# A change to a kernel

A Trainium2 kernel in raw Bass. Each change is traced through the code before it is run; then its result is given, and at the end why.

## The inputs

The reference program's inputs, by name, type and shape:

~~~text
x: float32 [16, 128, 256]
ctx_512: float32 [16, 128, 64]
L0_attn_conv_w: float32 [8192, 1, 4]
L0_attn_w_qkv: float32 [256, 8192]
L0_attn_w_z: float32 [256, 4096]
L0_attn_w_b: float32 [256, 32]
L0_attn_w_a: float32 [256, 32]
L0_attn_w_out: float32 [4096, 256]
L0_attn_dt_bias: float32 [32]
L0_attn_A_log: float32 [32]
L0_attn_norm_w: float32 [128]
L0_ffn_Wr: float32 [256, 7]
L0_ffn_br: float32 [7]
L0_ffn_gate_bias: float32 [7]
L0_ffn_Wup: float32 [7, 256, 256]
L0_ffn_bup: float32 [7, 256]
L0_ffn_Wgate: float32 [7, 256, 256]
L0_ffn_bgate: float32 [7, 256]
L0_ffn_Wdown: float32 [7, 256, 256]
L0_ffn_bdown: float32 [7, 256]
L0_ffn_Wsu: float32 [256, 256]
L0_ffn_bsu: float32 [256]
L0_ffn_Wsg: float32 [256, 256]
L0_ffn_bsg: float32 [256]
L0_ffn_Wsd: float32 [256, 256]
L0_ffn_bsd: float32 [256]
~~~

## The kernel

This version passes the check below. Parts that the changes do not touch are left out, as marked.

~~~python
import concourse.bass as bass
from concourse import mybir
from contextlib import ExitStack
# ... lines 4 to 12 stand in the diff
C_ONE, C_NW, C_M2, C_MQ, C_M1, C_PH, C_MH = 0, 1, 2, 3, 7, 9, 13
C_NK, C_R2, C_SK, C_NQ, C_SS, C_RR, C_XS = 24, 212, 144, 48, 96, 112, 128
C_DT, C_AL = 144, 176
W_KQ, W_V, W_Z = 0, 512, 1024
Q_BUP, Q_BGT, Q_WR, Q_BR, Q_GB, Q_W8, Q_MK = 0, 16, 32, 48, 56, 64, 72
Q_ST, Q_AG, Q_RS = 96, 192, 224
# ... lines 19 to 25 stand in the diff
cst xt_ps x_raw x_hi x_lo ba_ps ab pos e_ab u_ab ln_u inv_u a_exp sp gcum gcum_sb hj gt_ps gt_sb
hi_kq lo_kq hi_v lo_v hi_z lo_z wo_scaled
kq_proj kq_tap3 kq_conv kq_silu sq nq_mm nq_row nq_tr nq nk r2 rk sk kq_mm bp
dec dec_exp inv
zeros u1 u1_sb t64 t64_sb tt64 tt64_sb u2 u2_sb tt128 tt128_sb
z_mm z_silu v_proj v_tap3 v_conv v_silu v_tr vv d_mm delta o_mm og ss xs rr on on_tr on_T out_mm y_add
# ... lines 32 to 50 left out
def mixed_steps(first, ramp, last, order):
    for b in range(B + 5):
        e0 = 2 * (b - 5)
        for step in (order if b >= RAMP else last if b == RAMP - 1 else ramp if b else first).split():
            kind, i = step[0], int(step[-1]) if step[-1].isdigit() else 0
            back = 2 if kind == "Z" else kind in "SWVETXA"
# ... lines 57 to 92 left out
def decoder_layer(nc, x, ctx_kv, conv_w, w_qkv, w_z, w_b, w_a, w_out, dt_bias, a_log, norm_w,
# ... lines 94 to 101 left out
    with st:
        width = {}
        def sb(name, *dims):
            n = 1
            for d in dims:
                n *= d
            t = st.enter_context(nc.sbuf_tensor(name, [128, n], f32))
            width[name] = n
            return t
        def at(t, off, dims, p0=0, pn=128):
            w = width[t.name]
            return bass.AP(t, p0 * w + off, [[w, pn]] + [list(d) for d in dims])
# ... lines 114 to 116 left out
        def ps(i, off=0, dims=((1, 512),), p0=0, pn=128):
            return at(PS[i], off, dims, p0, pn)
        sem = {k: st.enter_context(nc.semaphore("s_" + k)) for k in SEMS}
        sem_e = [st.enter_context(nc.semaphore(f"s_ld_e{e8}")) for e8 in range(4)]
# ... lines 121 to 125 left out
        scratch = nc.dram_tensor("decay_rows", [HV, B, S], f32).ap()
        x_scr = nc.dram_tensor("x_blocks", [2, 4, 32, 32, 32], f32).ap()
# ... lines 128 to 134 stand in the diff
        WO = sb("WO", 2, 256)
        EB = sb("EB", 3, 2, 4, 128)
        A1 = sb("A1", 2, 4, 128)
        A2 = sb("A2", 2, 4, 128)
        Q2 = sb("Q2", 2, 4, 128)
        SZ = sb("SZ", 2, 4, 2, 128)
        DL = sb("DL", 8, 128)
        X = sb("X", 32, 32)
        TI = sb("TI", 32, 32)
        TM = sb("TM", 1024)
        UT = sb("UT", 256)
# ... lines 146 to 149 left out
        SM = sb("SM", 244)
        PICK = sb("PICK", 63)
        NQR = sb("NQR", 128)
        RK = sb("RK", 32)
        def sbr(name, n, dt=f32r, stack=st):
            t = stack.enter_context(nc.sbuf_tensor(name, [128, n], dt))
            width[name] = n
            return t
        with ExitStack() as first:
            BP = sbr("BP", SLOTS * 2048, f32, stack=first)
            XH, XL = sbr("XH", 4096, stack=first), sbr("XL", 4096, stack=first)
# ... lines 161 to 169 stand in the diff
        def x_part(i):
            return (i % 2) * 2048 + (i // 2) * 512
        full = [[1, 1024]]
        idn = at(IDN, 0, [[1, 128]])
        one = at(SM, C_ONE, [[1, 1]])
        pr8 = range(8)
# ... lines 176 to 182 stand in the diff
            return at(BP, (n % SLOTS) * 2048 + off, dims, p0, pn)
        def on_buf(k):
# ... lines 185 to 194 stand in the diff
            return at(X2, (g % 2) * 2048 + 1024 + off, [[1, n]])
        def u_buf(idx, off, n):
            return at((DL, A2)[idx % 2], off, [[1, n]])
        def u_hi(idx, off, n):
            return at(UW, (idx % 2) * 2048 + off, [[1, n]])
        def u_lo(idx, off, n):
            return at(UW, (idx % 2) * 2048 + 1024 + off, [[1, n]])
        def s_buf(idx, off, n):
            return at(SZ, (idx % 2) * 1024 + off, [[1, n]])
        def we(idx, part, off, n):
            return at(WE, (idx % 4) * 2048 + part * 512 + off, [[1, n]])
        def w_down(idx, off, n):
            return at(EB, 2048 + (idx % 2) * 512 + off, [[1, n]])
        with nc.Block() as block:
            @block.sync
            def _(sp):
# ... lines 211 to 245 left out
                def store_x(n):
# ... lines 247 to 250 left out
                    for c in range(4):
                        sp.dma_start(x_scr[j % 2, c, 8 * g:8 * g + 8].rearrange("i s t -> s i t"),
                                     slot(n, 32 * c, [[256, 8], [1, 32]], 32 * c, 32)).then_inc(sem["st_x"], 16)
                def load_x(j):
                    sp.wait_ge(sem["st_x"], 256 * (j + 1))
                    if j:
                        sp.wait_ge(sem["inv"], INV_OPS * j)
                    sp.dma_start(at(X, 0, full), x_scr[j % 2].rearrange("c i s t -> (c i) (s t)")).then_inc(sem["ld_xb"], 16)
                def store_t(j):
                    sp.wait_ge(sem["inv"], INV_OPS * (j + 1))
                    if j >= 2:
                        sp.wait_ge(sem["ld_tt"], 256 * (j - 1))
                    sp.dma_start(tt_scr[j % 2].rearrange("c i s t -> (c i) (s t)"), at(TI, 0, full)).then_inc(sem["st_t"], 16)
                    sp.wait_ge(sem["tn"], j + 1)
                    if j >= 2:
                        sp.wait_ge(sem["ld_ta"], 192 * (j - 1))
                    sp.dma_start(tn_scr[j % 2].rearrange("c i s t -> (c i) (s t)"), at(TM, 0, full)).then_inc(sem["st_tn"], 16)
                def load_ta(m):
                    j, g = divmod(m, 4)
# ... lines 270 to 276 stand in the diff
                def load_tt(m):
# ... lines 278 to 289 stand in the diff
                    if n >= 3:
                        sp.wait_ge(sem["bp"], 4 * (n - 3) + 4)
# ... lines 292 to 295 left out
                                     ).then_inc(ld_rows[n % 3], 16)
                def load_raw(e8):
# ... lines 298 to 306 stand in the diff
                    sp.dma_start(hl_scr[e8], halves(e8, 0, 2048)).then_inc(st_hl[e8 % 2], 16)
                load_kq(0)
# ... lines 309 to 320 left out
                sp.wait_ge(st_rows[1], 128)
                load_rows(2)
# ... lines 323 to 329 stand in the diff
                        load_x(n // 4 - 1)
                    if 0 <= m < NSTEP and m % 4 == 1 and m // 4 + 1 < HK:
                        load_z(m // 4 + 1)
                    if n % 4 == 1 and n // 4 + 1 < HK:
# ... lines 334 to 349 stand in the diff
                        store_halves(e8)
                        if e8 + 2 < 8:
                            load_raw(e8 + 2)
                    if m == NSTEP - 4:
                        sp.wait_ge(sem["st_t"], 16 * HK)
                        sp.wait_ge(sem["st_tn"], 16 * HK)
                        sp.wait_ge(sem["kq_mm"], 2 * NSTEP)
# ... lines 357 to 369 left out
                sp.wait_ge(sem["o_mm"], 2 * NSTEP)
                for j in range(2):
                    sp.wait_ge(st_hl[j], 64)
                for idx in range(32):
                    e8 = idx % 8
# ... lines 375 to 380 left out
                    sp.dma_start(at(WE, (idx % 4) * 2048, [[1, 2048]]).bitcast(f32), hl_scr[e8]).then_inc(sem_e[idx % 4], 16)
                    if idx >= 2:
                        sp.wait_ge(sem["down"], 2 * (idx - 2) + 2)
                    sp.dma_start(w_down(idx, 0, 512).rearrange("p (k n) -> p k n", k=2),
                                 (wsd if e8 == 7 else wdown[e8]).rearrange("(k p) n -> p k n", p=128)).then_inc(ld_down[idx % 2], 16)
# ... lines 386 to 390 left out
            def _(pool):
# ... lines 392 to 396 left out
                def split_lo(name, off, j):
                    pool.wait_ge(sem["hi_" + name], j + 1)
                    pool.tensor_tensor(at(WL, off, [[1, 512]]), at(WR, off, [[1, 512]]), at(WH, off, [[1, 512]]).bitcast(f32),
                                       ALU.subtract).then_inc(sem["lo_" + name], 1)
# ... lines 401 to 423 left out
                def block_keys(b):
                    pool.wait_ge(sem["x1_T"], 2 * b + 2)
                    if b >= 2:
                        pool.wait_ge(sem["score"], max(N_SCORE[b - 2, i] for i in pr8))
                    elif b == 0:
                        pool.wait_ge(sem["d_mm"], 2 * NSTEP)
# ... lines 430 to 447 left out
                def split_raw_lo(e8):
                    for part in range(2):
                        pool.wait_ge(sem["raw_hi"], 2 * e8 + part + 1)
                        pool.tensor_tensor(halves(e8, part * 1024 + 512, 512).bitcast(f32r), raw(e8, part * 512, 512),
                                           halves(e8, part * 1024, 512), ALU.subtract).then_inc(sem["raw_lo"], 1)
                split_lo("kq", W_KQ, 0)
                decay(0)
                for n in range(NT):
                    m, k = n - LAG3, n - LAG4
                    vn = m + 1
                    s1, s3, sv = n < NSTEP, 0 <= m < NSTEP, 0 <= vn < NSTEP
                    if n % 4 == 3 and EARLY <= n and n + 1 < NSTEP:
                        split_lo("kq", W_KQ, n // 4 + 1)
                    for e8 in SPLITS.get(n, ()):
                        split_raw_lo(e8)
                    if sv and vn % 4 == 3 and vn + 1 < NSTEP:
                        split_lo("v", W_V, vn // 4 + 1)
                    if s3 and m % 4 == 3 and m + 1 < NSTEP:
# ... lines 466 to 473 stand in the diff
                        if n:
                            pool.wait_ge(sem["nq_mm"], n)
                        pool.tensor_tensor(at(Q2, 0, full), at(buf, 0, full), at(buf, 0, full), ALU.mult).then_inc(sem["sq"], 1)
                    if 0 < k < NSTEP and k % 4 == 0:
                        scale_wo(k // 4)
                    if EARLY - 1 <= n and n + 2 < NSTEP:
                        decay(n + 2)
                    if n == 5:
                        split_lo("v", W_V, 0)
                        split_lo("z", W_Z, 0)
# ... lines 484 to 509 left out
                    if m == NSTEP - 2:
# ... lines 511 to 513 left out
                        pool.wait_ge(sem["kq_mm"], 2 * NSTEP)
# ... lines 515 to 528 left out
                for kind, a, i in POOL_STEPS:
# ... lines 530 to 533 left out
                    elif kind == "r0":
                        for kt in range(2):
# ... lines 536 to 538 left out
                            elif a:
                                pool.wait_ge(sem["o_mm"], 2 * NSTEP)
# ... lines 541 to 558 left out
            def _(act):
                def split_hi(name, off, j):
                    act.wait_ge(sem["ld_" + name], (32 if name == "kq" else 16) * (j + 1))
                    if j and name == "kq":
                        act.wait_ge(sem["kq_proj"], 8 * j)
                    if j and name == "v":
                        act.wait_ge(sem["v_proj"], 8 * j)
                    if j and name == "z":
# ... lines 567 to 573 stand in the diff
                    if n == 0:
                        act.wait_ge(sem["ld_small"], 96)
                    for i, tile in enumerate((HK + n // 4, n // 4)):
                        act.wait_ge(sem["kq_proj"], 2 * n + 1 + i)
                        act.activation(at(kq_buf(n), i * 512, [[1, 512]]), ps(i), ACT.Copy,
                                       scale=at(CW, tile * 4 + 3, [[1, 1]])).then_inc(sem["kq_tap3"], 1)
                def decay_exp(n):
                    act.wait_ge(sem["dec"], 2 * n + 2)
                    act.activation(at(EB, (n % 3) * 1024, full), at(EB, (n % 3) * 1024, full), ACT.Exp).then_inc(sem["dec_exp"], 1)
# ... lines 583 to 588 stand in the diff
                def on_T(k, i):
                    act.wait_ge(sem["on_tr"], 2 * k + 1 + i)
                    act.wait_ge(sem["o_mm"], 2 * k + 2)
                    act.activation(at(on_buf(k), i * 512, [[1, 512]]), ps(4 + i), ACT.Copy).then_inc(sem["on_T"], 1)
                def z_silu(m, i):
                    if i == 0 and m >= 2:
                        act.wait_ge(sem["on_tr"], 2 * (m - 2) + 2)
# ... lines 596 to 605 left out
                def x1_T(b):
                    act.wait_ge(sem["x1_tr"], b + 1)
                    if b >= 2:
                        act.wait_ge(sem["score"], max(N_SCORE[b - 2, i] for i in pr8))
                    if b == 0:
                        act.wait_ge(sem["inv"], INV_OPS * HK)
                    act.activation(at(X, (b % 2) * 256, [[1, 256]]), ps(t_bank(b), 0, [[1, 256]]), ACT.Copy,
# ... lines 613 to 615 left out
                    act.activation(at(X, 512 + (b % 2) * 256, [[1, 256]]), ps(t_bank(b), 256, [[1, 256]]), ACT.Copy).then_inc(sem["x1_T"], 1)
                def split_raw_hi(e8):
                    act.wait_ge(ld_raw[e8 % 2], 32 * (e8 // 2 + 1))
# ... lines 619 to 630 stand in the diff
                    act.activation(at(XH, x_part(i), [[1, 512]]), at(BP, x_part(i), [[1, 512]]), ACT.Copy).then_inc(sem["x_hi"], 1)
                    if i == 3:
                        split_hi("kq", W_KQ, 0)
# ... lines 634 to 644 left out
                for h in range(2):
                    act.wait_ge(sem["ln_u"], h + 1)
# ... lines 647 to 658 stand in the diff
                    if s3 and m:
                        squares(m - 1, 1)
# ... lines 661 to 673 stand in the diff
                        z_silu(m, 0)
                    if s3:
# ... lines 676 to 689 stand in the diff
                        v_tap3(vn, 1)
                    if n == 5:
                        split_hi("v", W_V, 0)
# ... lines 693 to 702 stand in the diff
                        split_hi("z", W_Z, m // 4 + 1)
                    for e8 in SPLITS.get(n, ()):
                        split_raw_hi(e8)
                    if n == 0:
                        decay_exp(0)
                    if n < EARLY:
# ... lines 709 to 726 stand in the diff
                    if s3:
                        if s4:
                            act.wait_ge(sem["out_mm"], 2 * k + 2 if m < NSTEP - 1 else 2 * k)
                        for i in range(2):
                            act.wait_ge(sem["d_mm"], 2 * m + 1 + i)
                            act.activation(at(DL, i * 512, [[1, 512]]), ps(4 + i), ACT.Copy).then_inc(sem["delta"], 1)
                    if EARLY <= n and n + 1 < NSTEP:
                        kq_tap3(n + 1)
                    if sv:
                        act.wait_ge(sem["sk"], vn // 4 + 1)
                        if m >= 0:
                            act.wait_ge(sem["d_mm"], 2 * m + 2)
                        for b in range(4):
                            act.wait_ge(sem["v_tr"], 2 * vn + 1 + b // 2)
                            act.activation(at(VV, b * 256, [[1, 256]]), ps(4 + b // 2, (b % 2) * 256, [[1, 256]]), ACT.Copy,
                                           scale=at(SM, C_SK + (vn % 8) * 4 + b, [[1, 1]])).then_inc(sem["vv"], 1)
                    if s3:
                        act.wait_ge(sem["o_mm"], 2 * m + 2)
                        squares(m, 0)
                    if m == NSTEP - 1:
# ... lines 747 to 753 stand in the diff
                for kind, a, i in ACT_STEPS:
# ... lines 755 to 765 left out
                    elif kind == "w" and i % 2:
# ... lines 767 to 769 left out
                        act.activation(at(WT, i * 512, [[1, 512]]), ps(w_bank(a, i)), ACT.Copy).then_inc(sem["wt_act"], 1)
                    elif kind == "n":
                        x1_T(a)
                    elif kind == "r0":
                        for kt in range(2):
# ... lines 775 to 778 left out
                            act.activation(at(Q2, kt * 512, [[1, 512]]), ps(2 + kt), ACT.Copy).then_inc(sem["x2_T"], 1)
                            if a >= 2:
                                act.wait_ge(sem["up"], 16 * (a - 1))
                            act.activation(x2_hi(a, kt * 512, 512), ps(2 + kt), ACT.Copy).then_inc(sem["x2_hi"], 1)
# ... lines 783 to 785 left out
                    elif kind == "r3":
# ... lines 787 to 789 left out
                        act.activation(at(U2, 0, [[1, 512]], 0, 8), ps(2, 0, [[1, 512]], 0, 8), ACT.Copy).then_inc(sem["p_T"], 1)
# ... lines 791 to 806 left out
            def _(dve):
# ... lines 808 to 820 left out
                inv = sem["inv"]
                def inverse(j):
# ... lines 823 to 826 left out
                    dve.tensor_copy(at(TI, 0, [[33, 32]]), at(RK, 0, [[1, 32]])).then_inc(inv, 1)
                    dve.scalar_tensor_tensor(at(TI, 1, [[66, 16]]), at(X, 1, [[66, 16]]), -1.0, at(RK, 0, [[2, 16]]), ALU.mult,
                                             ALU.mult).then_inc(inv, 1)
                    done = INV_OPS * j + 2
                    yield 200
                    dve.wait_ge(inv, done)
                    dve.tensor_tensor(at(TI, 1, [[66, 16]]), at(TI, 1, [[66, 16]]), at(RK, 1, [[2, 16]]), ALU.mult).then_inc(inv, 1)
# ... lines 834 to 837 left out
                    for s in (2, 4, 8):
                        nb, blk = 16 // s, 66 * s
                        mid = ([s * s, nb * s], [1, s], [s, s])
                        for it in range(min(nb, s)):
                            if nb <= s:
                                o, xo, to = it * s ** 3, it * blk + s, it * blk
                                dims = ([[s * s, s], [s, s], [1, s]], [[0, s], [32, s], [1, s]], [[32, s], [1, s], [0, s]])
                            else:
                                o, xo, to = it * s * s, s, it * 32
                                dims = ([[s ** 3, nb], [s, s], [1, s]], [[blk, nb], [32, s], [1, s]], [[blk, nb], [1, s], [0, s]])
# ... lines 848 to 852 left out
                        dve.tensor_reduce(at(UT, 0, [[1, nb * s * s]]), at(TM, 0, mid), AX.X, ALU.add,
                                          negate=False).then_inc(inv, 1)
                        done += 1
                        yield 100 + nb * s * s * s
                        for it in range(min(nb, s)):
                            if nb <= s:
                                o, xo, to = it * s ** 3, it * blk + s * 33, it * s * s
                                dims = ([[s * s, s], [s, s], [1, s]], [[0, s], [32, s], [1, s]], [[s, s], [1, s], [0, s]])
                            else:
                                o, xo, to = it * s * s, s * 33, it * s
                                dims = ([[s ** 3, nb], [s, s], [1, s]], [[blk, nb], [32, s], [1, s]], [[s * s, nb], [1, s], [0, s]])
                            dve.wait_ge(inv, done)
                            dve.tensor_tensor(at(TM, o, dims[0]), at(TI, xo, dims[1]), at(UT, to, dims[2]), ALU.mult).then_inc(inv, 1)
                            done += 1
                            yield 100 + nb * s * s * s // min(nb, s)
                        dve.wait_ge(inv, done)
                        dve.tensor_reduce(at(TI, s, [[blk, nb], [32, s], [1, s]]), at(TM, 0, mid),
                                          AX.X, ALU.add, negate=True).then_inc(inv, 1)
                        done += 1
                        yield 100 + nb * s * s * s
                    for q4 in range(4):
                        k0, kn = 4 * q4, 16 - 4 * q4
                        dve.wait_ge(inv, done)
                        dve.tensor_tensor(at(TM, 0, [[16 * kn, 4], [16, kn], [1, 16]]), at(X, k0 * 32 + 16, [[0, 4], [32, kn], [1, 16]]),
                                          at(TI, k0 * 32 + k0, [[32, 4], [1, kn], [0, 16]]), ALU.mult).then_inc(inv, 1)
                        done += 1
                        yield 100 + 64 * kn
                        dve.wait_ge(inv, done)
                        dve.tensor_reduce(at(UT, k0, [[1, 4], [16, 16]]), at(TM, 0, [[16 * kn, 4], [1, 16], [16, kn]]), AX.X,
                                          ALU.add).then_inc(inv, 1)
                        done += 1
                        yield 100 + 64 * kn
                    for q4 in range(4):
                        i0, kn = 4 * q4, 4 * q4 + 4
                        dve.wait_ge(inv, done)
                        dve.tensor_tensor(at(TM, 0, [[16 * kn, 4], [16, kn], [1, 16]]),
                                          at(TI, 16 * 32 + 16 + i0, [[1, 4], [32, kn], [0, 16]]),
                                          at(UT, 0, [[0, 4], [16, kn], [1, 16]]), ALU.mult).then_inc(inv, 1)
                        done += 1
                        yield 100 + 64 * kn
                        dve.wait_ge(inv, done)
                        dve.tensor_reduce(at(TI, 16 + i0, [[1, 4], [32, 16]]), at(TM, 0, [[16 * kn, 4], [1, 16], [16, kn]]), AX.X,
                                          ALU.add, negate=True).then_inc(inv, 1)
# ... lines 896 to 907 left out
                def norm_x1(g):
                    dve.wait_ge(sem["y_add"], 2 * (NSTEP - 4 + g) + 2)
                    if g == 0:
                        dve.wait_ge(sem["kq_mm"], 2 * NSTEP)
# ... lines 912 to 932 left out
                def norm_apply(b, aggr, rs, done, power):
# ... lines 934 to 940 stand in the diff
                    dve.wait_ge(sem["xt_ps"], i + 1)
                    dve.tensor_copy(at(BP, x_part(i), [[1, 512]]), ps(x_part(i) // 512)).then_inc(sem["x_raw"], 1)
                def x_low(i):
                    dve.wait_ge(sem["x_hi"], i + 1)
                    dve.tensor_tensor(at(XL, x_part(i), [[1, 512]]), at(BP, x_part(i), [[1, 512]]),
# ... lines 946 to 962 left out
                spl = sem["sp"]
# ... lines 964 to 993 left out
                def products(n, h):
                    dve.wait_ge(sem["dec_exp"], n + 1)
                    if n >= SLOTS:
                        dve.wait_ge(sem["o_mm"], 2 * (n - SLOTS) + 2)
                    dve.wait_ge(sem["kq_mm"], 2 * n + 1 + h)
# ... lines 999 to 1009 left out
                def gate(m, i):
                    dve.wait_ge(sem["z_silu"], 2 * m + 1 + i)
                    dve.wait_ge(sem["o_mm"], 2 * m + 1 + i)
# ... lines 1013 to 1037 left out
                for n in range(NT):
                    m, k = n - LAG3, n - LAG4
                    vn = m + 1
                    s1, s3, s4, sv = n < NSTEP, 0 <= m < NSTEP, 0 <= k < NSTEP, 0 <= vn < NSTEP
# ... lines 1042 to 1112 left out
                for kind, a, i in DVE_STEPS:
# ... lines 1114 to 1200 left out
                    elif kind == "d":
                        g, e8 = divmod(a, 8)
# ... lines 1203 to 1221 left out
            def _(pe):
# ... lines 1223 to 1232 left out
                def kq_proj(n):
# ... lines 1234 to 1239 left out
                    vn = n - 1 - LAG3 + 1
# ... lines 1241 to 1249 left out
                    pe.wait_ge(sem["sq"], n + 1)
# ... lines 1251 to 1294 left out
                    pe.wait_ge(sem["sp"], 6 * h + 6)
# ... lines 1296 to 1312 left out
                def v_proj(n, i):
                    if n % 4 == 0 and i == 0:
                        pe.wait_ge(sem["lo_v"], n // 4 + 1)
                    if n + LAG3 - 1 < NSTEP:
                        pe.wait_ge(sem["kq_conv"], 6 * (n + LAG3 - 1) + 5 + i)
                    else:
                        pe.wait_ge(sem["v_conv"], 6 * (n - 1) + 5 + i)
                    proj(i, W_V + 128 * i, n % 4).then_inc(sem["v_proj"], 1)
                def on_tr(k, i):
                    if i == 0:
                        pe.wait_ge(sem["on"], k + 1)
                    if k + 1 < NSTEP:
                        pe.wait_ge(sem["z_silu"], 2 * (k + 1) + 1 + i)
                    else:
                        pe.wait_ge(sem["delta"], 2 * NSTEP)
                    for j in range(4):
                        t = pe.transpose(ps(4 + i, j * 128, [[1, 128]]), at(SZ, (k % 2) * 1024 + (4 * i + j) * 128, [[1, 128]]), idn)
                    t.then_inc(sem["on_tr"], 1)
                def out_proj(k, i):
# ... lines 1332 to 1334 left out
                    if k + 2 >= NSTEP:
                        pe.wait_ge(sem["og"], 2 * NSTEP - i)
# ... lines 1337 to 1343 stand in the diff
                        for v in range(2):
                            t = pe.matmul(ps(7 - i, b * 256, [[1, 256]]), at(on_buf(k), (4 * i + 2 * b + v) * 128, [[1, 128]]),
                                          at(WO, v * 256, [[1, 256]]), start=(v == 0), stop=(v == 1))
# ... lines 1347 to 1353 stand in the diff
                    if m:
                        pe.wait_ge(sem["on_T"], 2 * (m - 1) + 1 + i)
                    else:
                        pe.wait_ge(sem["z_silu"], 2 * m + 1 + i)
# ... lines 1358 to 1376 stand in the diff
                                      start=True, stop=True)
                    t.then_inc(sem["o_mm"], 1)
                decay_sums(0)
                for n in range(NT):
                    m, k = n - LAG3, n - LAG4
                    vn = m + 1
# ... lines 1383 to 1396 stand in the diff
                        kq_proj(n + 1)
                    if 1 <= n <= NSTEP:
# ... lines 1399 to 1435 stand in the diff
                        for b in range(4):
# ... lines 1437 to 1442 left out
                            t = pe.matmul(ps(2 + b // 2, (b % 2) * 256, [[1, 256]]), at(buf, b * 128, [[1, 128]]),
# ... lines 1444 to 1466 stand in the diff
                        out_proj(k, 1)
# ... lines 1468 to 1471 left out
                    if n >= EARLY:
                        kq_proj(n + 1)
                    if sv:
                        pe.wait_ge(sem["v_silu"], vn + 1)
# ... lines 1476 to 1495 left out
                for kind, a, i in PE_STEPS:
# ... lines 1497 to 1572 left out
                    elif kind == "u":
                        g, e8 = divmod(a, 8)
# ... lines 1575 to 1605 left out
def kernel(**inputs):
    import numpy as _np
# ... lines 1608 to 1614 stand in the diff
        arrays[f"in_{name}_dram"] = a
# ... lines 1616 to 1620 left out
~~~

## The check

Each version is built for the chip and then run in the instruction-level simulator with its race detector on. The run must end, and the outputs must be finite and agree with the reference within bounds. A version can fail by a data race, a semaphore race, a deadlock, NaN or inf, wrong values, a read of memory that it has not written, or a refusal by the build. The simulator fills memory that was never written with NaN and refuses most reads of bytes that still belong to an earlier tile.

## Change 1, to the kernel above

~~~diff
--- before.py
+++ after.py
@@ -4,9 +4,9 @@
 B, S, H = 16, 128, 256
 HV, HK = 32, 16
 NSTEP = 4 * HK
-LAG3, LAG4 = 8, 9
-EARLY = 7
-SLOTS = 9
+LAG3, LAG4 = 9, 10
+EARLY = 8
+SLOTS = 10
 RING = 12
 NT = NSTEP + LAG4
 NEG = -1.0e30
@@ -19,7 +19,7 @@
 Q_MX, Q_RC, Q_XO = 256, 288, 320
 Q_G, Q_BG, Q_F1, Q_F2, Q_T, Q_S, Q_P = 576, 608, 640, 672, 704, 736, 768
 Q_ST2, Q_AG2, Q_RS2 = 832, 844, 848
-SPLITS = {NSTEP + 3: (0,), NSTEP + 4: (1, 2), NSTEP + 5: (3, 4), NSTEP + 6: (5, 6), NSTEP + 7: (7,)}
+SPLITS = {NSTEP + 4: (0,), NSTEP + 5: (1, 2), NSTEP + 6: (3, 4), NSTEP + 7: (5, 6), NSTEP + 8: (7,)}
 INV_OPS = 41
 SEMS = """ld_x ld_small ld_kq ld_v ld_z ld_wo ld_rows0 ld_rows1 ld_rows2 ld_ctx ld_c st_rows0 st_rows1 st_out
 ld_d0 ld_d1 ld_raw0 ld_raw1 raw_hi raw_lo st_hl0 st_hl1 st_x ld_xb st_t st_tn ld_tt ld_ta tn
@@ -128,7 +128,7 @@
         tt_scr = nc.dram_tensor("tt_blocks", [2, 4, 32, 32, 32], f32).ap()
         tn_scr = nc.dram_tensor("tn_blocks", [2, 4, 32, 32, 32], f32).ap()
         Y = sb("Y", B, H)
-        TTF = sb("TTF", 8, 128)
+        TTF = sb("TTF", 2, 8, 128)
         TA = sb("TA", 8, 64)
         U1 = sb("U1", 8, 32)
         U2 = sb("U2", 8, 64)
@@ -161,9 +161,8 @@
             WH, WL = sbr("WH", 1536, stack=first), sbr("WL", 1536, stack=first)
             WR = sbr("WR", 1536, f32, stack=first)
             VV = sbr("VV", 1024, f32, stack=first)
-        X2 = sbr("X2", 4096)
+        X2, UW, WE = sbr("X2", 4096), sbr("UW", 4096), sbr("WE", 8192)
         CX = sb("CX", 4096)
-        WE, UW = sbr("WE", 8192), sbr("UW", 4096)
         KB = sb("KB", 16, 128)
         SC = sb("SC", 32, 128)
         WT = sb("WT", 32, 128)
@@ -176,7 +175,7 @@
         def q(off, dims, p0=0, pn=128):
             return at(A1, off, dims, p0, pn)
         def kq_buf(n):
-            return A2 if n < 6 and n % 2 else A1
+            return A2 if n < 8 and n % 2 else A1
         def z_half(m, i):
             return at(SZ, (m % 2) * 1024 + i * 512, [[1, 512]])
         def slot(n, off, dims, p0=0, pn=128):
@@ -185,10 +184,12 @@
             return A2 if k == NSTEP - 2 else DL
         def y_row(b):
             return at(Y, b * 256, [[1, 256]])
+        def tt(u, off, dims, p0=0, pn=128):
+            return at(TTF, (u % 2) * 1024 + off, dims, p0, pn)
         def raw(e8, off=0, n=1024):
-            return at(BP, 2048 + 1024 * (e8 % 2) + off, [[1, n]])
+            return at(BP, 2048 * 4 + 1024 * (e8 % 2) + off, [[1, n]])
         def halves(e8, off, n):
-            return at(BP, 2048 * (4 + e8 % 2) + off, [[1, n]])
+            return at(BP, 2048 * (5 + e8 % 2) + off, [[1, n]])
         def x2_hi(g, off, n):
             return at(X2, (g % 2) * 2048 + off, [[1, n]])
         def x2_lo(g, off, n):
@@ -270,7 +271,7 @@
                     if g == 0:
                         sp.wait_ge(sem["st_tn"], 16 * (j + 1))
                     if m:
-                        sp.wait_ge(sem["u2"], 2 * m)
+                        sp.wait_ge(sem["u2"], m)
                     for c, off in enumerate((0, 32, 0)):
                         sp.dma_start(at(TA, off, [[64, 8], [1, 32]], 32 * c, 32),
                                      tn_scr[j % 2, c, 8 * g:8 * g + 8].rearrange("i s t -> s i t")).then_inc(sem["ld_ta"], 16)
@@ -278,12 +279,12 @@
                     j, g = divmod(m, 4)
                     if g == 0:
                         sp.wait_ge(sem["st_t"], 16 * (j + 1))
-                    if m:
-                        sp.wait_ge(sem["d_mm"], 2 * m)
+                    if m >= 2:
+                        sp.wait_ge(sem["d_mm"], 2 * (m - 2) + 2)
                     else:
                         sp.wait_ge(sem["zeros"], 1)
                     for c in range(4):
-                        sp.dma_start(at(TTF, 32 * c, [[128, 8], [1, 32]], 32 * c, 32),
+                        sp.dma_start(tt(m, 32 * c, [[128, 8], [1, 32]], 32 * c, 32),
                                      tt_scr[j % 2, c, 8 * g:8 * g + 8].rearrange("i s t -> s i t")).then_inc(sem["ld_tt"], 16)
                 def load_rows(n):
                     hk, g = divmod(n, 4)
@@ -298,9 +299,9 @@
                     if e8 >= 2:
                         sp.wait_ge(sem["raw_lo"], 2 * (e8 - 2) + 2)
                     else:
-                        sp.wait_ge(sem["o_mm"], 2 * (NSTEP - 9) + 2)
+                        sp.wait_ge(sem["o_mm"], 2 * (NSTEP - 10) + 2)
                     for part, w in enumerate((wsu, wsg) if e8 == 7 else (wup[e8], wgate[e8])):
-                        sp.dma_start(at(BP, 2048 + 1024 * (e8 % 2) + part * 512, [[256, 2], [1, 256]]),
+                        sp.dma_start(at(BP, 2048 * 4 + 1024 * (e8 % 2) + part * 512, [[256, 2], [1, 256]]),
                                      w.rearrange("(k p) n -> p k n", p=128)).then_inc(ld_raw[e8 % 2], 16)
                 def store_halves(e8):
                     sp.wait_ge(sem["raw_lo"], 2 * e8 + 2)
@@ -323,7 +324,7 @@
                 load_wo(0)
                 for n in range(NT):
                     m, k = n - LAG3, n - LAG4
-                    vn = m + 1
+                    vn, wn = m + 1, m + 2
                     if 0 < k < NSTEP and k % 4 == 0:
                         load_wo(k // 4)
                     if n % 4 == 0 and 4 <= n <= NSTEP:
@@ -334,16 +335,16 @@
                         load_kq(n // 4 + 1)
                     if 0 <= vn < NSTEP and vn % 4 == 1 and vn // 4 + 1 < HK:
                         load_v(vn // 4 + 1)
-                    if 0 <= vn < NSTEP and vn % 4 == 0:
-                        store_t(vn // 4)
-                    if 0 <= vn < NSTEP:
-                        load_ta(vn)
-                        load_tt(vn)
+                    if 0 <= wn < NSTEP and wn % 4 == 0:
+                        store_t(wn // 4)
+                    if 0 <= wn < NSTEP:
+                        load_ta(wn)
+                        load_tt(wn)
                     if n < NSTEP:
                         store_x(n)
                     if n + 3 < NSTEP:
                         load_rows(n + 3)
-                    if n == NSTEP + 1:
+                    if n == NSTEP + 2:
                         load_raw(0)
                         load_raw(1)
                     for e8 in SPLITS.get(n, ()):
@@ -466,8 +467,8 @@
                         split_lo("z", W_Z, m // 4 + 1)
                     if n < EARLY:
                         decay(n + 1)
-                        if n == 2:
-                            split_lo("kq", W_KQ, 1)
+                        if n in (2, 6):
+                            split_lo("kq", W_KQ, n // 4 + 1)
                     if s1:
                         buf = kq_buf(n)
                         pool.wait_ge(sem["kq_silu"], n + 1)
@@ -567,7 +568,7 @@
                         act.wait_ge(sem["z_mm"], 8 * j)
                     act.activation(at(WH, off, [[1, 512]]), at(WR, off, [[1, 512]]), ACT.Copy).then_inc(sem["hi_" + name], 1)
                 def kq_tap3(n):
-                    back = n - 2 if n < 6 else n - 1
+                    back = n - 2 if n <= 8 else n - 1
                     if back >= 0:
                         act.wait_ge(sem["kq_mm"], 2 * back + 2)
                         act.wait_ge(sem["sq"], back + 1)
@@ -583,6 +584,9 @@
                 def v_tap3(n, i):
                     if n:
                         act.wait_ge(sem["v_tr"], 2 * n)
+                    elif i == 0:
+                        act.wait_ge(sem["kq_mm"], 2 * 7 + 2)
+                        act.wait_ge(sem["sq"], 7 + 1)
                     act.wait_ge(sem["v_proj"], 2 * n + 1 + i)
                     act.activation(at(A2, i * 512, [[1, 512]]), ps(i), ACT.Copy,
                                    scale=at(CW, (32 + 2 * (n // 4) + i) * 4 + 3, [[1, 1]])).then_inc(sem["v_tap3"], 1)
@@ -619,12 +623,14 @@
                     if e8 >= 2:
                         act.wait_ge(st_hl[e8 % 2], 16 * (e8 // 2))
                     else:
-                        act.wait_ge(sem["o_mm"], 2 * (NSTEP - 6 + e8) + 2)
+                        act.wait_ge(sem["o_mm"], 2 * (NSTEP - 9 + e8) + 2)
                     for part in range(2):
                         act.activation(halves(e8, part * 1024, 512).bitcast(f32r), raw(e8, part * 512, 512), ACT.Copy).then_inc(sem["raw_hi"], 1)
-                def u2_copy(m, i):
-                    act.wait_ge(sem["u2"], 2 * m + 1 + i)
-                    act.activation(at(U2, i * 256, [[1, 256]], 64, 64), ps(7, i * 256, [[1, 256]], 64, 64), ACT.Copy,
+                def u2_copy(n):
+                    act.wait_ge(sem["u2"], n + 1)
+                    if n:
+                        act.wait_ge(sem["tt128"], n)
+                    act.activation(at(U2, 0, [[1, 512]], 64, 64), ps(7, 0, [[1, 512]], 64, 64), ACT.Copy,
                                    scale=-1.0).then_inc(sem["u2_sb"], 1)
                 for i in range(8):
                     act.wait_ge(sem["x_raw"], i + 1)
@@ -647,12 +653,12 @@
                     act.activation(at(DL, h * 512, [[1, 512]]), at(X, h * 512, [[1, 512]]), ACT.Exp, scale=-1.0).then_inc(sem["inv_u"], 1)
                 for n in range(NT):
                     m, k = n - LAG3, n - LAG4
-                    vn = m + 1
+                    vn, wn = m + 1, m + 2
                     s1, s3, s4, sv = n < NSTEP, 0 <= m < NSTEP, 0 <= k < NSTEP, 0 <= vn < NSTEP
                     if n % 4 == 3 and EARLY <= n and n + 1 < NSTEP:
                         split_hi("kq", W_KQ, n // 4 + 1)
-                    if s3:
-                        act.wait_ge(sem["u1"], m + 1)
+                    if sv:
+                        act.wait_ge(sem["u1"], vn + 1)
                         for i in range(2):
                             act.activation(at(U1, 0, [[1, 256]], 32 + 64 * i, 32), ps(6 + i, 0, [[1, 256]], 32 + 64 * i, 32), ACT.Copy,
                                            scale=-1.0).then_inc(sem["u1_sb"], 1)
@@ -661,13 +667,13 @@
                     if s1:
                         act.wait_ge(sem["kq_conv"], 6 * n + 6)
                         act.activation(at(kq_buf(n), 0, full), at(kq_buf(n), 0, full), ACT.Silu).then_inc(sem["kq_silu"], 1)
-                    if s3:
-                        act.wait_ge(sem["tt64"], m + 1)
+                    if sv:
+                        act.wait_ge(sem["tt64"], vn + 1)
                         for i in range(2):
-                            act.activation(at(TTF, 32 + 64 * i, [[128, 8], [1, 32]], 64 * i, 32),
+                            act.activation(tt(vn, 32 + 64 * i, [[128, 8], [1, 32]], 64 * i, 32),
                                            ps(6 + i, 0, [[32, 8], [1, 32]], 64 * i, 32), ACT.Copy).then_inc(sem["tt64_sb"], 1)
-                    if s3:
-                        act.wait_ge(sem["t64"], m + 1)
+                    if sv:
+                        act.wait_ge(sem["t64"], vn + 1)
                         act.activation(at(TA, 0, [[64, 8], [1, 32]], 32, 32), ps(6, 256, [[1, 256]], 32, 32),
                                        ACT.Copy).then_inc(sem["t64_sb"], 1)
                     if s3:
@@ -676,14 +682,12 @@
                         z_silu(m, 1)
                     if s1 and sv and vn % 4 == 3:
                         split_hi("v", W_V, vn // 4 + 1)
-                    if s3 and not s1:
-                        u2_copy(m, 0)
                     if sv:
                         v_tap3(vn, 0)
                     if n < EARLY:
                         kq_tap3(n + 1)
-                        if n == 2:
-                            split_hi("kq", W_KQ, 1)
+                        if n in (2, 6):
+                            split_hi("kq", W_KQ, n // 4 + 1)
                     if s1 and s3 and m % 4 == 3:
                         split_hi("z", W_Z, m // 4 + 1)
                     if sv:
@@ -693,10 +697,12 @@
                         split_hi("z", W_Z, 0)
                     if m == NSTEP - 1:
                         x1_T(0)
-                    if s3 and s1:
-                        u2_copy(m, 0)
+                    if sv:
+                        u2_copy(vn)
                     if s3:
-                        u2_copy(m, 1)
+                        act.wait_ge(sem["tt128"], m + 1)
+                        act.activation(tt(m, 64, [[128, 8], [1, 64]], 0, 64), ps(6, 0, [[64, 8], [1, 64]], 0, 64),
+                                       ACT.Copy).then_inc(sem["tt128_sb"], 1)
                     if not s1 and sv and vn % 4 == 3 and vn + 1 < NSTEP:
                         split_hi("v", W_V, vn // 4 + 1)
                     if not s1 and s3 and m % 4 == 3 and m + 1 < NSTEP:
@@ -709,18 +715,15 @@
                         decay_exp(n + 1)
                     if s4 and k < NSTEP - 1:
                         on_T(k, 0)
-                    if sv and vn % 4 == 0:
-                        act.wait_ge(sem["inv"], INV_OPS * (vn // 4 + 1))
+                    if 0 <= wn < NSTEP and wn % 4 == 0:
+                        act.wait_ge(sem["inv"], INV_OPS * (wn // 4 + 1))
                         act.activation(at(TM, 0, [[1, 32], [32, 32]]), at(TI, 0, [[32, 32], [1, 32]]), ACT.Copy).then_inc(sem["tn"], 1)
                     if s4 and k < NSTEP - 1:
                         on_T(k, 1)
-                    if s3:
-                        act.wait_ge(sem["tt128"], m + 1)
-                        act.activation(at(TTF, 64, [[128, 8], [1, 64]], 0, 64), ps(6, 0, [[64, 8], [1, 64]], 0, 64),
-                                       ACT.Copy).then_inc(sem["tt128_sb"], 1)
-                    if EARLY <= n and n % 2 and n + 1 < NSTEP:
+                    if EARLY <= n and n % 2 == 0 and n + 1 < NSTEP:
                         decay_exp(n + 1)
-                        decay_exp(n + 2)
+                        if n + 2 < NSTEP:
+                            decay_exp(n + 2)
                     if sv:
                         act.wait_ge(sem["v_conv"], 6 * vn + 6)
                         act.activation(at(A2, 0, full), at(A2, 0, full), ACT.Silu).then_inc(sem["v_silu"], 1)
@@ -747,7 +750,7 @@
                         squares(m, 1)
                     if m in (NSTEP - 3, NSTEP - 2):
                         act.wait_ge(sem["ld_ctx"], 16)
-                        act.wait_ge(sem["o_mm"], 2 * (NSTEP - 7) + 2)
+                        act.wait_ge(sem["o_mm"], 2 * (NSTEP - 5) + 2)
                         for g in range(2 * (m - NSTEP + 3), 2 * (m - NSTEP + 3) + 2):
                             act.activation(at(CX, 8 * g, [[32, 128], [1, 8]]), at(TI, 0, [[8, 128], [1, 8]]),
                                            ACT.Copy).then_inc(sem["ctx_rep"], 1)
@@ -934,7 +937,7 @@
                     dve.wait_ge(power, b + 1)
                     dve.tensor_scalar(y_row(b), y_row(b), q(aggr, [[1, 1]]), q(rs, [[1, 1]]), ALU.subtract,
                                       ALU.mult).then_inc(done, 1)
-                dve.memset(at(TTF, 0, full), 0.0)
+                dve.memset(at(TTF, 0, [[1, 2048]]), 0.0)
                 dve.memset(at(TA, 0, [[1, 512]]), 0.0).then_inc(sem["zeros"], 1)
                 dve.memset(at(TI, 0, full), 0.0).then_inc(sem["zeros"], 1)
                 for i in range(8):
@@ -1337,7 +1340,7 @@
                         if k + 1 == NSTEP:
                             pe.wait_ge(sem["y_add"], 2 * (k - 1) + 1 + i)
                     elif i == 0:
-                        pe.wait_ge(sem["u2_sb"], 2 * (k + 1) + 2)
+                        pe.wait_ge(sem["u2_sb"], k + 3)
                     else:
                         pe.wait_ge(sem["tt128_sb"], k + 2)
                     for b in range(2):
@@ -1347,7 +1350,10 @@
                     t.then_inc(sem["out_mm"], 1)
                 def tt128(m, pr):
                     return pe.matmul(ps(6, pr * 64, [[1, 64]], 0, 64), at(U2, pr * 64, [[1, 64]], 64, 64),
-                                     at(TTF, pr * 128 + 64, [[1, 64]], 64, 64), start=True, stop=True)
+                                     tt(m, pr * 128 + 64, [[1, 64]], 64, 64), start=True, stop=True)
+                def u2(n, pr):
+                    return pe.matmul(ps(7, pr * 64, [[1, 64]], 64, 64), slot(n, pr * 256 + 64, [[1, 64]], 0, 64),
+                                     at(TA, pr * 64, [[1, 64]], 0, 64), start=True, stop=True)
                 def deltas(m, i):
                     if i == 0:
                         pe.wait_ge(sem["tt128_sb"], m + 1)
@@ -1358,19 +1364,17 @@
                     pe.wait_ge(sem["vv"], 4 * m + 2 + 2 * i)
                     for j in range(4):
                         pr = 4 * i + j
-                        t = pe.matmul(ps(4 + i, j * 128, [[1, 128]]), at(TTF, pr * 128, [[1, 128]]), at(VV, pr * 128, [[1, 128]]),
+                        t = pe.matmul(ps(4 + i, j * 128, [[1, 128]]), tt(m, pr * 128, [[1, 128]]), at(VV, pr * 128, [[1, 128]]),
                                       start=True, stop=True)
                     t.then_inc(sem["d_mm"], 1)
                 def outputs(m, i):
                     pe.wait_ge(sem["delta"], 2 * m + 1 + i)
-                    if m == NSTEP - 1 and i:
-                        pe.wait_ge(sem["u2_sb"], 2 * m + 2)
-                    elif m == NSTEP - 1:
+                    if m == NSTEP - 1 and i == 0:
                         pe.wait_ge(sem["tt128_sb"], m + 1)
-                    elif m:
+                    elif 0 < m < NSTEP - 1:
                         pe.wait_ge(sem["y_add"], 2 * (m - 1) + 2 - i)
-                    elif i:
-                        pe.wait_ge(sem["u2_sb"], m + 1)
+                    elif m == 0 and i:
+                        pe.wait_ge(sem["u2_sb"], m + 2)
                     for j in range(4):
                         pr = 4 * i + j
                         t = pe.matmul(ps(6 + i, j * 128, [[1, 128]]), slot(m, pr * 256 + 128, [[1, 128]]), at(DL, pr * 128, [[1, 128]]),
@@ -1383,14 +1387,14 @@
                     s1, s3, s4, sv = n < NSTEP, 0 <= m < NSTEP, 0 <= k < NSTEP, 0 <= vn < NSTEP
                     if s3:
                         z_proj(m, 0)
-                    if s3:
-                        pe.wait_ge(sem["ld_ta"], 48 * (m + 1))
-                        if m:
+                    if sv:
+                        pe.wait_ge(sem["ld_ta"], 48 * (vn + 1))
+                        if m >= 1:
                             pe.wait_ge(sem["og"], 2 * m)
                         for pr in pr8:
                             for i in range(2):
                                 r0 = 64 * i
-                                t = pe.matmul(ps(6 + i, pr * 32, [[1, 32]], r0 + 32, 32), slot(m, pr * 256 + r0 + 32, [[1, 32]], r0, 32),
+                                t = pe.matmul(ps(6 + i, pr * 32, [[1, 32]], r0 + 32, 32), slot(vn, pr * 256 + r0 + 32, [[1, 32]], r0, 32),
                                               at(TA, pr * 64, [[1, 32]], r0, 32), start=True, stop=True)
                         t.then_inc(sem["u1"], 1)
                     if n < EARLY:
@@ -1399,37 +1403,44 @@
                         norms(n - 1)
                     if s3:
                         z_proj(m, 1)
-                    if s3:
-                        pe.wait_ge(sem["ld_tt"], 64 * (m + 1))
-                        pe.wait_ge(sem["u1_sb"], 2 * m + 2)
+                    if sv:
+                        pe.wait_ge(sem["ld_tt"], 64 * (vn + 1))
+                        pe.wait_ge(sem["u1_sb"], 2 * vn + 2)
                         for pr in pr8:
-                            t = pe.matmul(ps(6, 256 + pr * 32, [[1, 32]], 32, 32), at(TTF, pr * 128 + 32, [[1, 32]], 32, 32),
+                            t = pe.matmul(ps(6, 256 + pr * 32, [[1, 32]], 32, 32), tt(vn, pr * 128 + 32, [[1, 32]], 32, 32),
                                           at(U1, pr * 32, [[1, 32]], 32, 32), start=True, stop=True)
                         t.then_inc(sem["t64"], 1)
-                    if s3:
                         for pr in pr8:
                             for i in range(2):
                                 r0 = 32 + 64 * i
                                 t = pe.matmul(ps(6 + i, pr * 32, [[1, 32]], 64 * i, 32), at(U1, pr * 32, [[1, 32]], r0, 32),
-                                              at(TTF, pr * 128 + r0, [[1, 32]], r0, 32), start=True, stop=True)
+                                              tt(vn, pr * 128 + r0, [[1, 32]], r0, 32), start=True, stop=True)
                         t.then_inc(sem["tt64"], 1)
-                    if sv:
                         v_proj(vn, 0)
                     if n % 4 == 0 and 4 <= n <= NSTEP:
                         norms_tr(n // 4 - 1)
-                    if sv and s1:
+                    if sv:
                         v_proj(vn, 1)
                     if m == NSTEP - 1:
                         x1_tr(0)
+                    if sv:
+                        pe.wait_ge(sem["t64_sb"], vn + 1)
+                        pe.wait_ge(sem["tt64_sb"], 2 * vn + 2)
                     if s3:
-                        pe.wait_ge(sem["t64_sb"], m + 1)
-                        pe.wait_ge(sem["tt64_sb"], 2 * m + 2)
-                        for pr in range(4):
-                            t = pe.matmul(ps(7, pr * 64, [[1, 64]], 64, 64), slot(m, pr * 256 + 64, [[1, 64]], 0, 64),
-                                          at(TA, pr * 64, [[1, 64]], 0, 64), start=True, stop=True)
-                        t.then_inc(sem["u2"], 1)
-                    if sv and not s1:
-                        v_proj(vn, 1)
+                        pe.wait_ge(sem["u2_sb"], m + 1)
+                    for pr in pr8:
+                        if s3:
+                            t = tt128(m, pr)
+                            if pr == 7:
+                                t.then_inc(sem["tt128"], 1)
+                        if sv:
+                            t = u2(vn, pr)
+                            if pr == 7:
+                                t.then_inc(sem["u2"], 1)
+                    if s4 and k < NSTEP - 1:
+                        on_tr(k, 0)
+                    if s4 and k < NSTEP - 1:
+                        on_tr(k, 1)
                     if s1:
                         buf = kq_buf(n)
                         pe.wait_ge(sem["kq_silu"], n + 1)
@@ -1444,23 +1455,6 @@
                                           at(buf, b * 128, [[512, 2], [1, 128]]), start=True, stop=True)
                             if b % 2:
                                 t.then_inc(sem["kq_mm"], 1)
-                    if s3:
-                        pe.wait_ge(sem["u2_sb"], 2 * m + 1)
-                        for pr in range(4):
-                            t = pe.matmul(ps(7, (4 + pr) * 64, [[1, 64]], 64, 64), slot(m, (4 + pr) * 256 + 64, [[1, 64]], 0, 64),
-                                          at(TA, (4 + pr) * 64, [[1, 64]], 0, 64), start=True, stop=True)
-                            if pr == 3:
-                                t.then_inc(sem["u2"], 1)
-                            tt128(m, pr)
-                    if s4 and k < NSTEP - 1:
-                        on_tr(k, 0)
-                    if s4 and k < NSTEP - 1:
-                        on_tr(k, 1)
-                    if s3:
-                        pe.wait_ge(sem["u2_sb"], 2 * m + 2)
-                        for pr in range(4, 8):
-                            t = tt128(m, pr)
-                        t.then_inc(sem["tt128"], 1)
                     if s4 and k < NSTEP - 2:
                         out_proj(k, 0)
                     if s4 and k < NSTEP - 2:
@@ -1608,7 +1602,7 @@
     import concourse.bacc as _bacc
     from concourse import mybir as _mybir
     from concourse.bass_utils import run_bass_kernel_spmd as _run
-    nc = _bacc.Bacc("TRN2", target_bir_lowering=False, num_devices=1)
+    nc = _bacc.Bacc("TRN2", target_bir_lowering=False, num_devices=1, dynamic_dma_scratch_size=1024)
     arrays, args = {}, []
     for name in _INS:
         a = _np.ascontiguousarray(inputs[name])
~~~

### Trace

1. Hunks in order.
- Constants: LAG3/LAG4 become 9/10, EARLY 8, SLOTS 10; SPLITS moves to loops 68..72.
- TTF gets two halves. The X2/UW/WE/CX order changes. kq_buf alternates up to n=7. raw moves to slot 4, halves to slots 5 and 6.
- Sync: load_ta waits u2 >= m; load_tt waits d_mm of step-2; both run for wn. load_raw moves to n=66.
- Pool and Activation: the kq split also runs at n=6. v_tap3(0) gets waits. u2_copy covers 512 columns. The u1/t64/tt64 copies run for vn. tt128_sb moves up, tn goes with wn, dec_exp pairs start on even n.
- Vector: the memset covers 2048 columns.
- PE: u1, t64, tt64 and u2 run for vn, tt128 for m. on_tr moves ahead of kq_mm. out_proj and outputs waits change.
- Build: dynamic_dma_scratch_size=1024.

2. Space. BP grows by 2048 floats and TTF by 1024, so 12 KiB. The first group is 20480+8192+3072+1536+1024 = 34304 floats. The printed outer buffers sum to 20947 floats. The Trainium skill gives 224 KiB with 16 KiB of descriptor scratch; the old total 32256+19923 = 52179 had to fit 53248, so the unseen buffers are at most 1069 floats. The new sum is at most 56320 floats = 225280 bytes, against 229376-1024 = 228352 if the argument is bytes per partition. That fits. Printed DMAs are issued from sync, which needs no descriptor ring in SBUF.

3. Aliasing. X2 covers BP slots 0 and 1, UW 2 and 3, WE 4..7, CX 8 and 9; KB starts at 20480, as before. With ten slots the last users are 60→0, 61→1, 62→2, 63→3, 54→4, 55→5, 56→6, 58→8, 59→9. CX writes wait o_mm 2*(64-5)+2, which is step 59. load_raw waits step 54. halves wait 55 and 56. WE loads wait o_mm 128 and both st_hl counts at 64. KB waits d_mm 128, after the last projection reads of XH. These close.

4. BP reuse. products(n) waits o_mm of n-10, issued in PE loop n-1. The distance matches LAG3=9.

5. A2. kq_tap3(7) waits step 5; kq_tap3(8) writes A1 and waits step 6, the previous A1 user; kq_tap3(9) waits step 8. v starts on A2 at n=8 and waits kq_mm 16 and sq 8, which is step 7, the last A2 user.

6. kq weights. Splits come at n=2 (j=1), n=6 (j=2), n=11 (j=3). At n=6 split_hi waits kq_proj 16, and kq_tap3(7) just before it already needs those. load_kq(2) is issued at n=5. PE needs j=2 for kq_proj(8) in loop 7. No block is skipped.

7. Decay. Pool: decay(n+1) up to 8, then decay(9) at n=7. Activation: dec_exp up to 8, then 9,10 at n=8, and finally 63 alone at n=62 because of the new guard. decay(10) needs rows behind bp of step 7, already past. No cycle appears.

8. Triangular loads. wn = n-7 equals the old vn, so inverse, tn and store_t keep their loop numbers. load_ta(wn) waits u2 >= wn, meaning u2(wn-1), the last reader of TA. load_tt(wn) waits d_mm of wn-2, the last reader of that half; for 0 and 1 it waits the zeroing. Both waits are met in PE loop n, before the data is needed in loop n+1.

9. Banks 6 and 7, middle trip m=20, vn=21. u1(21) waits og 40, so gate(19) has read both banks. t64 waits u1_sb 44. The joint group waits t64_sb 22, tt64_sb 44 and u2_sb 21. tt128(20) writes bank 6 partitions 0..63; u2(21) writes bank 7 partitions 64..127. u2_copy(21) waits u2 22 and tt128 21, so U2 is free. out_proj(19,0) waits u2_sb 22 for bank 7; out_proj(19,1) waits tt128_sb 21 for bank 6. outputs(20) waits y_add(19). Every printed handover closes.

10. First trips. n=8 has m=-1: only u2(0) is issued, u2_copy(0) skips tt128. At m=0, outputs(0,1) waits u2_sb 2, which is u2(1). outputs(0,0) is covered by tt128_sb in deltas.

11. Last trip, m=63. sv is false, so the og wait in front of u1 goes. Does tt128(63) overwrite bank 6 while gate(62,0) reads it? The printed wait u2_sb 64 is met in Activation loop m=62, before o_mm(62), so it does not order gate(62). x1_tr(0) precedes it and depends on the norm of y, which Vector makes late. Its wait, the z_proj waits and Vector's order are left out. The place stays open. outputs(63) on both banks is closed: on_tr(62,0) waits on >= 63, which presumably comes after gate(62). out_proj(62,·) waits og.

12. on_tr moved ahead of kq_mm(n). PE now needs on(k) before kq_mm(n). If Vector ran products(n) before gate(k), on which on(k) depends, this would be a cycle; those Vector lines are left out. The old order did not need on(k) before kq_mm(n). No printed line forms a cycle.

13. Activation order: u2_copy(vn) then tt128_sb(m). PE issues both groups before anything that needs the copies. At m=63 x1_T(0) comes first and PE issues x1_tr(0) ahead of tt128. No hang. The operand starts 0, 32, 64 and 96 stay legal for the array tiles.

14. Weighing. Slots, buffers and counts agree throughout. The riskiest new access is tt128(63) into bank 6 after gate(62), resting on x1_tr(0) behind Vector's norm; next is on_tr before kq_mm. In the printed body the repeated handovers close by og 2*m, u2_sb m+1 and tt128. The forecast is a pass, with a PSUM data race at the last step as the main alternative.

Verdict before the run: it passes the check (chance of passing: 66 in 100).

### Result

The version passed the check. It also gave the right result on a Trainium2 chip.

## Why change 1 passed

A near version deadlocked:

~~~text
DeadlockException: Deadlock detected!
simulate(): machine quiescent with 12 timeline(s) still parked — deadlock:
  Core 0: ACT waits for PL, PL waits for ACT.
  Core 0: ACT is stuck at I-3604 (EventSemaphore, just before kernel.py:579): s_sq (Sem159) is 6 and must be >= 7. PL I-1847 (TensorTensor, kernel.py:477) would add 1, but comes 2 instructions after I-1844, where PL is stuck; 57 more instructions would add to it.
  Core 0: PL is stuck at I-1844 (TensorTensor, kernel.py:400): s_hi_kq (Sem148) is 2 and must be >= 3. ACT I-3610 (Activation, kernel.py:569) would add 1, but comes 4 instructions after I-3604, where ACT is stuck; 13 more instructions would add to it.
[cut]
~~~

From that version to this one:

~~~diff
--- before.py
+++ after.py
@@ -176,5 +176,5 @@
             return at(A1, off, dims, p0, pn)
         def kq_buf(n):
-            return A2 if n < 6 and n % 2 else A1
+            return A2 if n < 8 and n % 2 else A1
         def z_half(m, i):
             return at(SZ, (m % 2) * 1024 + i * 512, [[1, 512]])
@@ -569,5 +569,5 @@
                     act.activation(at(WH, off, [[1, 512]]), at(WR, off, [[1, 512]]), ACT.Copy).then_inc(sem["hi_" + name], 1)
                 def kq_tap3(n):
-                    back = n - 2 if n < 6 else n - 1
+                    back = n - 2 if n <= 8 else n - 1
                     if back >= 0:
                         act.wait_ge(sem["kq_mm"], 2 * back + 2)
@@ -585,4 +585,7 @@
                     if n:
                         act.wait_ge(sem["v_tr"], 2 * n)
+                    elif i == 0:
+                        act.wait_ge(sem["kq_mm"], 2 * 7 + 2)
+                        act.wait_ge(sem["sq"], 7 + 1)
                     act.wait_ge(sem["v_proj"], 2 * n + 1 + i)
                     act.activation(at(A2, i * 512, [[1, 512]]), ps(i), ACT.Copy,
~~~

The delicate place is the third key/query weight split, now in loop 6. Pool runs `split_lo("kq", W_KQ, n // 4 + 1)` before that loop's squares. It therefore needs `hi_kq` at 3 before it can raise `sq` from 6 to 7. Activation runs `kq_tap3(n + 1)`, here `kq_tap3(7)`, before `split_hi`, which raises `hi_kq` to 3.

In the near version `back = n - 2 if n < 6 else n - 1` gives `back` = 6, so `kq_tap3(7)` waits for `sq` 7. That closes the cycle in the message: Activation at I-3604 with `s_sq` 6, Pool at I-1844 with `s_hi_kq` 2.

Here `n <= 8` gives `back` = 5, so the wait is `sq` 6, met in Pool's loop 5. Activation reaches `split_hi` and Pool goes on.

The shorter wait is sound because `return A2 if n < 8 and n % 2 else A1` puts step 7 in A2, last used by step 5, while step 6 holds A1. Step 7 thus becomes A2's last key/query user, and `v_tap3(0, 0)` waits for `kq_mm` 16 and `sq` 8 before writing A2. Leaving out the `kq_buf` edit would likely give a data race on A1 (not run). Whether the two waits in `v_tap3` are needed is not shown: PE issues `kq_mm` of step 7 in loop 7, ahead of the `v_proj(0, 0)` that `v_tap3(0, 0)` already waits for.

The rule, from the code and the message: each queue issues in order, so a wait must not need an increment that stands behind the partner's own wait when that wait in turn needs an increment that stands behind this one.

The trace in hindsight. The forecast was right. Step 5 holds the deciding facts, that `kq_tap3(7)` "waits step 5" and that `v_tap3(0)` waits `kq_mm` 16 and `sq` 8. Step 6 looked at the loop 6 split but compared only `kq_proj` 16. It never set Pool's `split_lo` ahead of the squares against Activation's order, so the cycle next door was not tested.

One statement is false. Step 12 says that `z_silu(m)` needs only `z_mm`, but the printed `act.wait_ge(sem["on_tr"], 2 * (m - 2) + 2)` makes it wait for `on_tr` too. That is `on_tr` of step m-2, which PE issues one loop earlier, so no cycle follows. Steps 11 and 12 rested on left-out lines. The result settles step 12's doubt: `on_tr` ahead of `kq_mm` does not deadlock. For step 11 the race detector reported nothing on `tt128(63)` after `gate(62)`, and the chip's output was right, though the line that orders them is not printed. Step 2 rested on buffers whose declarations are left out and the meaning of the scratch argument; the build accepted the space.

To carry over. When a warm-up phase is lengthened so that a split moves into a new loop, list both engines' instructions of that loop in order, and check that the wait standing before one engine's half of the handshake needs nothing that stands behind the other engine's half. If a wait is shortened by alternating buffers, check the next user of each buffer too.
